# A change to a kernel

A Trainium2 kernel in raw Bass. Each change is traced through the code before it is run; then its result is given, and at the end why.

## The inputs

From the reference program:

~~~python
kernel_name = 'mk_cond_seq_d4_seqx_r8_df0d8f'
~~~

The reference program's inputs, by name, type and shape:

~~~text
x: float32 [8, 128, 128]
cond_1024: float32 [8, 128]
mask_BxS_ik0: int32 [8, 128]
L0_cond_wq: float32 [128, 128]
L0_cond_wk: float32 [32, 128]
L0_cond_wv: float32 [32, 128]
L0_cond_wo: float32 [128, 128]
L0_cond_w1: float32 [512, 128]
L0_cond_b1: float32 [512]
L0_cond_w2: float32 [128, 512]
L0_cond_b2: float32 [128]
L0_cond_wc: float32 [768, 128]
L0_cond_bc: float32 [768]
L1_cond_norm_g: float32 [128]
L1_cond_norm_b: float32 [128]
L1_cond_Wq: float32 [128, 128]
L1_cond_bq: float32 [128]
L1_cond_Wk: float32 [128, 128]
L1_cond_bk: float32 [128]
L1_cond_Wv: float32 [128, 128]
L1_cond_bv: float32 [128]
L1_cond_emb_W: float32 [128, 256]
L1_cond_emb_b: float32 [256]
L1_cond_sn_g: float32 [128]
L1_cond_sn_b: float32 [128]
L1_cond_out_W: float32 [128, 128]
L1_cond_out_b: float32 [128]
L2_cond_ln1_w: float32 [128]
L2_cond_ln1_b: float32 [128]
L2_cond_ln2_w: float32 [128]
L2_cond_ln2_b: float32 [128]
L2_cond_wq: float32 [128, 128]
L2_cond_bq: float32 [128]
L2_cond_wk: float32 [128, 128]
L2_cond_bk: float32 [128]
L2_cond_wv: float32 [128, 128]
L2_cond_bv: float32 [128]
L2_cond_wo: float32 [128, 128]
L2_cond_bo: float32 [128]
L2_cond_wt_attn: float32 [128, 256]
L2_cond_bt_attn: float32 [256]
L2_cond_wt_ffn: float32 [128, 256]
L2_cond_bt_ffn: float32 [256]
L2_cond_w1: float32 [128, 512]
L2_cond_b1: float32 [512]
L2_cond_w2: float32 [512, 128]
L2_cond_b2: float32 [128]
L3_cond_norm_w: float32 [128]
L3_cond_scale_w: float32 [128, 128]
L3_cond_scale_b: float32 [128]
L3_cond_shift_w: float32 [128, 128]
L3_cond_shift_b: float32 [128]
L3_cond_qkv_w: float32 [384, 128]
L3_cond_proj_w: float32 [128, 128]
L3_cond_proj_b: float32 [128]
L3_cond_mlp_w1: float32 [1024, 128]
L3_cond_mlp_b1: float32 [1024]
L3_cond_mlp_w2: float32 [128, 512]
L3_cond_mlp_b2: float32 [128]
~~~

## The kernel

This version passes the check below. Parts that the changes do not touch are left out, as marked.

~~~python
from contextlib import ExitStack
import concourse.bass as bass
from concourse import mybir
F32 = mybir.dt.float32
BF16 = mybir.dt.bfloat16
I32 = mybir.dt.int32
ALU = mybir.AluOpType
ACT = mybir.ActivationFunctionType
AX = mybir.AxisListType
B, T, D = 8, 128, 128
H, HD = 16, 8
GH = 4
NG = H // GH
U = 4
S = B // U
N = S * T
F = 512
FC = F // D
NATT = 3
NGROUPS = NATT * B * NG
NSEQ = NATT * B
MASKED = -1e30
WEIGHTS = [
    ("cond0", 6 * D), ("q0", D), ("k0", D), ("v0", D), ("o0", D), ("up0", F), ("down0", F),
    ("cond1", 2 * D), ("q1", D), ("k1", D), ("v1", D), ("o1", D),
# ... lines 26 to 28 left out
LOADS = [("cond0",), ("q0", "k0", "v0"), ("o0", "up0", "down0"), ("cond1", "q1", "k1", "v1", "o1"),
         ("cond2a", "cond2m", "q2", "k2", "v2", "o2"), ("up2", "down2"), ("cond3", "q3", "k3", "v3", "o3"),
         ("up3", "down3")]
VECTORS = [
# ... lines 33 to 35 left out
    ("bcond2a", 2), ("bcond2m", 2), ("bup2", FC), ("bdown2", 1),
    ("g3", 1), ("bcond3", 2), ("bo3", 1), ("bup3", 2 * FC), ("bdown3", 1),
]
CONST = 2 * D + GH + NG + S
NORMS = ["0a", "0m", "1a", "1s", "2a", "2m", "3a", "3m"]
EPS = 1e-5
EPS3 = 1e-6
def columns(items):
    at, out = 0, {}
    for name, n in items:
        out[name] = slice(at, at + n)
        at += n
    return out, at
WCOL, WTOTAL = columns(WEIGHTS)
VCOL, VTOTAL = columns(VECTORS)
def norm_steps(which, bank0, bank1):
    return [("stats", which, (bank0,)), ("normed", which, ()), ("turned", which, (bank1,))]
def plan():
    out = []
    def spread(u, first, step, steps):
        out.extend((first + i * step, u, *s) for i, s in enumerate(steps))
    for u in range(U):
        m = (u % 3,)
        first, step = [(-12, 1), (-11, 1), (-2, 1.5), (5, 1.5)][u]
# ... lines 60 to 79 left out
    for i, (_, u, kind, which, banks) in enumerate(out):
        if kind == "stats" and banks:
            upto = next(k for k, s in enumerate(out) if s[1:4] == (u, "normed", which))
            assert not any(set(s[4]) & set(banks) for s in out[i + 1:upto]), (u, which)
    return out
def build(nc, x_in, c_in, w_in, rows_in, mask_in, const_in, out):
    with ExitStack() as ctx:
        def sb(name, shape, dt=F32):
            return ctx.enter_context(nc.sbuf_tensor(name, shape, dt))
        def sem(name):
            return ctx.enter_context(nc.semaphore(name))
        def sems(name, n):
            return [sem(f"{name}{i}") for i in range(n)]
        w = sb("w", [128, WTOTAL])
        vec = sb("vec", [128, VTOTAL])
        rows = sb("rows", [128, 2, 1, D])
        mask_i = sb("mask_i", [128, B, T], I32)
        masked = sb("masked", [128, B, 1, T], BF16)
        first_row = sb("first_row", [128, T], BF16)
        const = sb("const", [128, CONST])
        ident = const[:, 0:D]
        blocks = const[:, D:2 * D]
        of_head = const[:, 2 * D:2 * D + GH]
        of_strip = const[:, 2 * D + GH:2 * D + GH + NG]
        minus_half = const[:, 2 * D + GH + NG:CONST]
        x_tok = sb("x_tok", [128, B, D])
        y_tok = sb("y_tok", [128, B, D])
        def per_unit(name, shape, n=U):
            tiles = [sb(f"{name}{i}", shape) for i in range(n)]
            return [tiles[u % n] for u in range(U)]
        xT = per_unit("xT", [128, S, T])
        xhat = per_unit("xhat", [128, S, D])
        hT = per_unit("hT", [128, S, T])
        qT = per_unit("qT", [128, S, T])
        kT = per_unit("kT", [128, S, T])
        q_strip = per_unit("q_strip", [128, S, NG, T])
        k_head = per_unit("k_head", [128, S, GH, T])
        v_pad = per_unit("v_pad", [128, S, H, 32])
        att = per_unit("att", [128, S, T])
        scaled = per_unit("scaled", [128, S, T], 2)
# ... lines 120 to 150 left out
        bq2_scaled = sb("bq2_scaled", [128, 1])
        bo2_full = sb("bo2_full", [128, 1])
        bup3_half = sb("bup3_half", [128, FC])
        probs = sb("probs", [128, 4, GH, T])
        probsT = sb("probsT", [128, 2, H, T])
        neg_max = sb("neg_max", [128, NGROUPS, GH])
        den = sb("den", [128, NSEQ, H])
        rden = sb("rden", [128, NSEQ, H, 1])
        rden_wide = sb("rden_wide", [128, 2, H, HD])
        rdenT = sb("rdenT", [128, 2, T])
        psum = [ctx.enter_context(nc.psum_tensor(f"ps{i}", [128, 512], F32)) for i in range(8)]
        ps_scores, ps_turned, ps_att, ps_dense = psum[0:2], psum[2:4], psum[4], psum[5:8]
        x_loaded, vec_loaded, const_loaded, row_loaded = sem("x_loaded"), sem("vec_loaded"), sem("const_loaded"), sem("row_loaded")
        w_loaded = sems("w_loaded", len(LOADS))
        stored = sem("stored")
        c_tanh_ready, silu_ready = sem("c_tanh_ready"), sem("silu_ready")
        cond_ready = sem("cond_ready")
        filled = sems("filled", 3)
        drained = sems("drained", 3)
        x_ready = sems("x_ready", U)
        var_ready, rstd_ready, xhat_ready = sems("var_ready", U), sems("rstd_ready", U), sems("xhat_ready", U)
        qk_ready = sems("qk_ready", U)
        lin_sub, lin_exp = sems("lin_sub", U), sems("lin_exp", U)
        lin_tanh, lin_silu = sems("lin_tanh", U), sems("lin_silu", U)
        gate_halves = sem("gate_halves")
        y_ready = sem("y_ready")
        scores_ready, max_ready, probs_ready = sem("scores_ready"), sem("max_ready"), sem("probs_ready")
        turned_ready, turned_read = sem("turned_ready"), sem("turned_read")
        rden_ready, att_ready, rdenT_ready, att_read = sem("rden_ready"), sem("att_ready"), sem("rdenT_ready"), sem("att_read")
        dve_own = sem("dve_own")
        STEPS = plan()
        FIRST, LAST = int(STEPS[0][0]) - 1, int(STEPS[-1][0]) + 2
        step_of = {(s[1], s[2], s[3]): s for s in STEPS}
        before, fills, drains, last_of = {}, {}, {}, {}
        n_fill, n_drain = [0, 0, 0], [0, 0, 0]
        SUMS = [("enter", 0), ("out", 0), ("down", 0), ("lin_out", 1), ("out", 2), ("down", 2), ("out", 3), ("down", 3)]
        BEFORE_NORM = {"0m": 2, "1a": 3, "2a": 4, "2m": 5, "3a": 6, "3m": 7}
# ... lines 188 to 196 left out
        gated_no = {s: i for i, s in enumerate(x for x in STEPS if x[2] == "gated")}
        def slots():
            for t in range(FIRST, LAST):
                yield t, [s for s in STEPS if int(s[0] - FIRST) + FIRST == t]
        def wait_done(eng, step, b):
            _, u, kind, arg, _ = step
            if (kind, arg) in SUMS:
                eng.wait_ge(x_ready[u], SUMS.index((kind, arg)) + 1)
            elif kind == "leave":
                eng.wait_ge(y_ready, u + 1)
            else:
                eng.wait_ge(drained[b], drains[step, b])
        def wait_written(eng, u, kind, arg):
            step = step_of[u, kind, arg]
            for b in step[4]:
                wait_done(eng, step, b)
        def wait_free(eng, step, b):
            if before[step, b] is not None:
                wait_done(eng, before[step, b], b)
        def wait_filled(eng, step, b):
            eng.wait_ge(filled[b], fills[step, b])
        def wait_weights(eng, name):
            eng.wait_ge(w_loaded[next(i for i, names in enumerate(LOADS) if name in names)], 16)
        def vcol(name, i=0):
            at = VCOL[name].start + i
            return vec[:, at:at + 1]
        def wcol(name, i=0):
            at = WCOL[name].start + i * D
            return w[:, at:at + D]
        def att_no(layer):
            return (0, 2, 3).index(layer)
        def group(g):
            a, r = divmod(g, B * NG)
            u, r = divmod(r, S * NG)
            return (0, 2, 3)[a], u, r // NG, r % NG
        def by_seq(tile):
            return tile.rearrange("p (s t) -> p s t", s=S)
        NO = {n: i for i, n in enumerate(NORMS)}
        block = ctx.enter_context(nc.Block())
        @block.sync
        def _(sp):
            sp.dma_start(vec[:, :], c_in).then_inc(vec_loaded, 16)
            sp.dma_start(x_tok[:, :, :], x_in.rearrange("b t d -> t b d")).then_inc(x_loaded, 16)
            for i in range(1, len(LOADS), 2):
                cols = slice(WCOL[LOADS[i][0]].start, WCOL[LOADS[i][-1]].stop)
                sp.dma_start(w[:, cols], w_in[:, cols]).then_inc(w_loaded[i], 16)
            for u in range(U):
                sp.wait_ge(y_ready, u + 1)
                sp.dma_start(out.rearrange("b t d -> t b d")[:, u * S:(u + 1) * S, :],
                             y_tok[:, u * S:(u + 1) * S, :]).then_inc(stored, 16)
            sp.wait_ge(stored, 16 * U)
        @block.gpsimd
        def _(pool):
            pool.dma_start(rows[:, :, :, :].rearrange("p a o d -> p (a o d)"), rows_in.partition_broadcast(128)).then_inc(row_loaded, 16)
            pool.dma_start(mask_i[:, :, :].rearrange("p b t -> p (b t)"), mask_in.partition_broadcast(128)).then_inc(row_loaded, 16)
            def power(u, which):
                pool.wait_ge(var_ready[u], NO[which] + 1)
                nc.gpsimd.tensor_tensor(rstd[:, u, :], base[:, u, :], minus_half, ALU.pow).then_inc(rstd_ready[u], 1)
            def operands(step):
                _, u, _, layer, (b,) = step
                wait_done(pool, step, b)
                for j in range(NG):
                    nc.gpsimd.tensor_scalar(q_strip[u][:, :, j, :], qT[u][:, :, :], of_strip[:, j:j + 1], 0.0,
                                            ALU.mult, ALU.add)
                for i in range(GH):
                    last = nc.gpsimd.tensor_scalar(k_head[u][:, :, i, :], kT[u][:, :, :], of_head[:, i:i + 1], 0.0,
                                                   ALU.mult, ALU.add)
                last.then_inc(qk_ready[u], 1)
            pool.wait_ge(const_loaded, 16)
            for t, steps in slots():
                for step in steps:
                    if step[2] == "stats":
                        power(step[1], step[3])
                    if step[2] == "lin_y":
                        power(step[1], "1s")
                    if step[2] == "qk":
                        operands(step)
        @block.scalar
        def _(act):
            cols = slice(WCOL[LOADS[0][0]].start, WCOL[LOADS[0][-1]].stop)
            act.dma_start(w[:, cols], w_in[:, cols]).then_inc(w_loaded[0], 16)
            act.dma_start(const[:, :], const_in).then_inc(const_loaded, 16)
            for i in range(2, len(LOADS), 2):
                cols = slice(WCOL[LOADS[i][0]].start, WCOL[LOADS[i][-1]].stop)
                act.dma_start(w[:, cols], w_in[:, cols]).then_inc(w_loaded[i], 16)
            act.wait_ge(vec_loaded, 16)
            nc.scalar.activation(c_tanh[:, :], vec[:, VCOL["c"]], ACT.Tanh, scale=0.5).then_inc(c_tanh_ready, 1)
            def exps(g):
                act.wait_ge(max_ready, g + 1)
                if g >= 4:
                    act.wait_ge(turned_ready, g - 3)
                for i in range(GH):
                    last = nc.scalar.activation(probs[:, g % 4, i, :], ps_scores[g % 2][:, i * T:(i + 1) * T], ACT.Exp,
                                                bias=neg_max[:, g, i:i + 1],
                                                accum_out=den[:, g // NG, GH * (g % NG) + i:GH * (g % NG) + i + 1])
                last.then_inc(probs_ready, 1)
            def inverse_sums(q):
                act.wait_ge(att_ready, q + 1)
                nc.scalar.activation(rdenT[:, q % 2, :], ps_att[:, T:2 * T], ACT.Copy).then_inc(rdenT_ready, 1)
            def dense(step):
                _, u, kind, arg, banks = step
                ps = [ps_dense[b] for b in banks]
                if kind == "enter":
                    wait_filled(act, step, banks[0])
                    nc.scalar.activation(xT[u][:, :, :], by_seq(ps[0][:, 0:N]), ACT.Copy).then_inc(x_ready[u], 1)
                if kind == "turned":
                    wait_filled(act, step, banks[0])
                    act.wait_ge(cond_ready, {"0": 1, "1": 2, "2": 4, "3": 5}[arg[0]])
                    for s in range(S):
                        i = S * u + s
                        last = nc.scalar.activation(hT[u][:, s, :], ps[0][:, s * T:(s + 1) * T], ACT.Identity,
                                                    scale=mod_a[:, NO[arg], i:i + 1], bias=mod_b[:, NO[arg], i:i + 1])
                    last.then_inc(drained[banks[0]], 1)
                    if arg == "1s":
                        wait_done(act, step, banks[0])
                        nc.scalar.activation(l_t[u][:, :, :], hT[u][:, :, :], ACT.Tanh).then_inc(lin_tanh[u], 1)
                if kind == "qk":
                    wait_filled(act, step, banks[0])
                    q, k = by_seq(ps[0][:, 0:N]), by_seq(ps[0][:, N:2 * N])
                    if arg == 2:
                        nc.scalar.activation(qT[u][:, :, :], q, ACT.Identity, scale=HD ** -0.5, bias=bq2_scaled[:, :])
                        last = nc.scalar.activation(kT[u][:, :, :], k, ACT.Identity, bias=vcol("bk2"))
                    else:
                        nc.scalar.activation(qT[u][:, :, :], q, ACT.Copy, scale=HD ** -0.5)
                        last = nc.scalar.activation(kT[u][:, :, :], k, ACT.Copy)
                    last.then_inc(drained[banks[0]], 1)
                if kind == "up":
                    for h in range(2):
                        wait_filled(act, step, banks[h])
                        for c in (2 * h, 2 * h + 1):
                            last = nc.scalar.activation(hid[u][:, c, :], ps[h][:, (c % 2) * N:(c % 2 + 1) * N], ACT.Gelu,
                                                        bias=vcol(f"bup{arg}", c))
                        last.then_inc(drained[banks[h]], 1)
                if kind == "gated":
                    n = gated_no[step]
                    wait_filled(act, step, banks[0])
                    if n >= 2:
                        prev = list(gated_no)[n - 2]
                        wait_done(act, prev, prev[4][0])
                    nc.scalar.activation(th[:, n % 2, :], ps[0][:, 0:N], ACT.Tanh, scale=0.5, bias=bup3_half[:, arg:arg + 1])
                    nc.scalar.activation(half[:, n % 2, :], ps[0][:, 0:N], ACT.Identity, scale=0.5,
                                         bias=bup3_half[:, arg:arg + 1]).then_inc(gate_halves, 1)
                if kind == "lin_qk":
                    act.wait_ge(lin_sub[u], 1)
                    nc.scalar.activation(l_e[u][:, 0, :, :], l_qs[u][:, :, :], ACT.Exp)
                    for s in range(S):
                        last = nc.scalar.activation(l_e[u][:, 1, s, :], l_k[u][:, s, :], ACT.Exp, bias=k_max[:, u, s:s + 1],
                                                    accum_out=k_sum[:, u, s:s + 1])
                    last.then_inc(lin_exp[u], 1)
                if kind == "lin_turn":
                    wait_filled(act, step, banks[0])
                    nc.scalar.activation(l_eT[u][:, :], ps[0][:, :], ACT.Copy).then_inc(drained[banks[0]], 1)
                if kind == "leave":
                    wait_filled(act, step, banks[0])
                    nc.scalar.activation(y_tok[:, u * S:(u + 1) * S, :], by_seq(ps[0][:, 0:N]), ACT.Copy).then_inc(y_ready, 1)
            for t, steps in slots():
                if 0 <= t < NGROUPS:
                    exps(t)
                if t >= 7 and (t - 7) % NG == 0 and (t - 7) // NG < NSEQ:
                    inverse_sums((t - 7) // NG)
                for step in steps:
                    dense(step)
        @block.vector
        def _(dve):
            own = [0]
            def link(ins):
                own[0] += 1
                ins.then_inc(dve_own, 1)
                dve.wait_ge(dve_own, own[0])
            for u in range(U):
                nc.vector.memset(v_pad[u][:, :, :, :], 0.0)
            link(nc.vector.memset(first_row[:, :], 0.0))
            nc.vector.memset(first_row[0:1, :], 1.0)
            dve.wait_ge(vec_loaded, 16)
            nc.vector.tensor_scalar(bq2_scaled[:, :], vcol("bq2"), HD ** -0.5, None, ALU.mult)
            nc.vector.tensor_scalar(bup3_half[:, :], vec[:, VCOL["bup3"].start:VCOL["bup3"].start + FC], 0.5, None, ALU.mult)
            link(nc.vector.tensor_scalar(c_half[:, :], vec[:, VCOL["c"]], 0.5, None, ALU.mult))
            dve.wait_ge(c_tanh_ready, 1)
            nc.vector.scalar_tensor_tensor(sil[:, :], c_tanh[:, :], 1.0, c_half[:, :], ALU.add, ALU.mult).then_inc(silu_ready, 1)
            def maxima(g):
                dve.wait_ge(scores_ready, g + 1)
                nc.vector.tensor_reduce(neg_max[:, g, :], ps_scores[g % 2][:, :].rearrange("p (h k) -> p h k", h=GH), AX.X,
                                        ALU.max, negate=True).then_inc(max_ready, 1)
            def turned_out(g):
                dve.wait_ge(turned_ready, g + 1)
                q = g // NG
                if q >= 2 and g % NG == 0:
                    dve.wait_ge(att_ready, q - 1)
                nc.vector.tensor_copy(probsT[:, q % 2, GH * (g % NG):GH * (g % NG + 1), :].rearrange("p h t -> p (h t)"),
                                      ps_turned[g % 2][:, :]).then_inc(turned_read, 1)
            def inverse(q):
                dve.wait_ge(probs_ready, NG * (q + 1))
                link(nc.vector.reciprocal(rden[:, q, :, 0], den[:, q, :]))
                if q >= 2:
                    dve.wait_ge(att_ready, q - 1)
                nc.vector.tensor_copy(rden_wide[:, q % 2, :, :], rden[:, q, :, :].broadcast_to([128, H, HD])).then_inc(rden_ready, 1)
            def normalise(q):
                _, u, s, _ = group(q * NG)
                dve.wait_ge(rdenT_ready, q + 1)
                nc.vector.tensor_tensor(att[u][:, s, :], ps_att[:, 0:T], rdenT[:, q % 2, :], ALU.mult).then_inc(att_read, 1)
            def statistics(u, which, src):
                for s in range(S):
# ... lines 399 to 403 left out
                if which[0] == "3":
                    link(nc.vector.tensor_tensor(base[:, u, :], mv[:, u, :, 0], mv[:, u, :, 0], ALU.mult))
                    link(nc.vector.tensor_tensor(base[:, u, :], base[:, u, :], mv[:, u, :, 1], ALU.add))
                    nc.vector.tensor_scalar(base[:, u, :], base[:, u, :], EPS3 * EPS3, None, ALU.max).then_inc(var_ready[u], 1)
                else:
                    nc.vector.tensor_scalar(base[:, u, :], mv[:, u, :, 1], EPS, None, ALU.add).then_inc(var_ready[u], 1)
            def row_source(u, which):
                if which == "0a":
                    return lambda s: x_tok[:, S * u + s, :]
                if which == "1s":
                    return lambda s: l_y[u][:, s, :]
                (b,) = step_of[u, "stats", which][4]
                return lambda s: ps_dense[b][:, s * T:(s + 1) * T]
            def add_scaled(step, name, gate):
                _, u, _, _, (b,) = step
                for s in range(S):
                    last = nc.vector.tensor_scalar(scaled[u][:, s, :], ps_dense[b][:, s * T:(s + 1) * T], vcol(name),
                                                   gate(S * u + s), ALU.add, ALU.mult)
                link(last)
                nc.vector.tensor_tensor(xT[u][:, :, :], xT[u][:, :, :], scaled[u][:, :, :], ALU.add).then_inc(x_ready[u], 1)
            def condition(step):
                _, _, _, arg, (b,) = step
                wait_filled(dve, step, b)
                ps = ps_dense[b]
                def plus_bias(first, n, name):
                    nc.vector.tensor_tensor(cnd[:, first:first + n, :], ps[:, 0:n * B].rearrange("p (i b) -> p i b", i=n),
                                            vec[:, VCOL[name]].rearrange("p (i o) -> p i o", o=1).broadcast_to([128, n, B]),
                                            ALU.add).then_inc(drained[b], 1)
                    wait_done(dve, step, b)
                def modulate(which, scale, shift, g, bias):
                    nc.vector.tensor_scalar(mod_a[:, NO[which], :], cnd[:, scale, :], 1.0, vcol(g), ALU.add, ALU.mult)
                    link(nc.vector.tensor_scalar(tmp[:, 0, :], cnd[:, scale, :], 1.0, vcol(bias), ALU.add, ALU.mult))
                    return nc.vector.tensor_tensor(mod_b[:, NO[which], :], tmp[:, 0, :], cnd[:, shift, :], ALU.add)
                if arg == "0":
                    plus_bias(0, 6, "bc0")
                    for which, i in (("0a", 0), ("0m", 3)):
                        nc.vector.tensor_scalar(mod_a[:, NO[which], :], cnd[:, i + 1, :], 1.0, None, ALU.add)
                        last = nc.vector.tensor_copy(mod_b[:, NO[which], :], cnd[:, i, :])
                    last.then_inc(cond_ready, 1)
                if arg == "1":
                    plus_bias(6, 2, "bcond1")
# ... lines 445 to 447 left out
                    for m in (mod_a, mod_b):
                        last = nc.vector.tensor_scalar(m[:, NO["1s"], :], m[:, NO["1s"], :], 0.5, None, ALU.mult)
                    last.then_inc(cond_ready, 1)
                if arg == "2a":
                    nc.vector.tensor_tensor(bo2_full[:, :], ps[:, 2 * B:2 * B + 1], vcol("bo2"), ALU.add)
                    plus_bias(8, 2, "bcond2a")
                    modulate("2a", 9, 8, "g2a", "b2a").then_inc(cond_ready, 1)
                if arg == "2m":
                    plus_bias(10, 2, "bcond2m")
                    modulate("2m", 11, 10, "g2m", "b2m").then_inc(cond_ready, 1)
                if arg == "3":
                    plus_bias(12, 2, "bcond3")
                    link(nc.vector.tensor_scalar(tmp[:, 1, :], cnd[:, 12, :], 1.0, 0.1, ALU.add, ALU.max))
                    for which in ("3a", "3m"):
                        nc.vector.tensor_scalar(mod_a[:, NO[which], :], tmp[:, 1, :], 10.0, vcol("g3"), ALU.min, ALU.mult)
                        last = nc.vector.tensor_copy(mod_b[:, NO[which], :], cnd[:, 13, :])
                    link(last)
                    dve.wait_ge(row_loaded, 32)
                    nc.vector.tensor_scalar(masked[:, :, 0, :], mask_i[:, :, :], 0.0, MASKED, ALU.is_equal, ALU.mult)\
                        .then_inc(cond_ready, 1)
            def dense(step):
                _, u, kind, arg, banks = step
                b = banks[0] if banks else None
# ... lines 471 to 517 left out
                if kind == "gated":
# ... lines 519 to 521 left out
                    nc.vector.scalar_tensor_tensor(hid[u][:, arg, :], ps[:, N:2 * N], vcol("bup3", FC + arg), silu_g[:, n % 2, :],
                                                   ALU.add, ALU.mult).then_inc(drained[b], 1)
                if kind == "lin_qk":
                    wait_filled(dve, step, b)
                    dve.wait_ge(row_loaded, 32)
                    nc.vector.tensor_tensor(l_q[u][:, :, :], by_seq(ps[:, 0:N]), rows[:, 0, :, :].broadcast_to([128, S, D]), ALU.add)
                    nc.vector.tensor_scalar(l_k[u][:, :, :], by_seq(ps[:, N:2 * N]), vcol("bk1"), None, ALU.add).then_inc(drained[b], 1)
                    wait_done(dve, step, b)
                    heads = l_q[u][:, :, :].rearrange("p s (h d) -> p (s h) d", d=HD)
                    nc.vector.tensor_reduce(k_max[:, u, :], l_k[u][:, :, :], AX.X, ALU.max, negate=True)
                    link(nc.vector.tensor_reduce(q_max[:, u, :], heads, AX.X, ALU.max, negate=True))
                    nc.vector.tensor_tensor(l_qs[u][:, :, :].rearrange("p s (h d) -> p (s h) d", d=HD), heads,
                                            q_max[:, u, :].rearrange("p (h o) -> p h o", o=1).broadcast_to([128, S * H, HD]),
                                            ALU.add).then_inc(lin_sub[u], 1)
                if kind == "lin_v":
                    wait_filled(dve, step, b)
# ... lines 538 to 550 left out
                if kind == "lin_y":
                    wait_filled(dve, step, b)
                    nc.vector.tensor_tensor(l_y[u][:, :, :].rearrange("p s (h d) -> p (s h) d", d=HD),
                                            ps[:, 0:N].rearrange("p (h d) -> p h d", d=HD),
                                            q_inv[:, u, :].rearrange("p (h o) -> p h o", o=1).broadcast_to([128, S * H, HD]),
                                            ALU.mult).then_inc(drained[b], 1)
                    wait_done(dve, step, b)
                    statistics(u, "1s", row_source(u, "1s"))
# ... lines 559 to 562 left out
            for t, steps in slots():
                if 0 <= t < NGROUPS:
                    maxima(t)
                if 2 <= t < NGROUPS + 2:
                    turned_out(t - 2)
                if t >= 5 and (t - 5) % NG == 0 and (t - 5) // NG < NSEQ:
                    inverse((t - 5) // NG)
                if t >= 7 and (t - 7) % NG == 0 and (t - 7) // NG < NSEQ:
                    normalise((t - 7) // NG)
                for step in steps:
                    dense(step)
        @block.tensor
        def _(pe):
            def scores(g):
                layer, u, s, j = group(g)
                if j == 0:
                    pe.wait_ge(qk_ready[u], att_no(layer) + 1)
                if g >= 2:
                    pe.wait_ge(probs_ready, g - 1)
                ps = ps_scores[g % 2]
                last = nc.tensor.matmul(ps[:, :], q_strip[u][:, s, j, :], k_head[u][:, s, :, :].rearrange("p h t -> p (h t)"),
                                        start=True, stop=layer != 3)
                if layer == 3:
                    pe.wait_ge(cond_ready, 5)
                    last = nc.tensor.matmul(ps[:, :].rearrange("p (h t) -> p h t", h=GH), first_row[:, :],
                                            masked[:, S * u + s, :, :].broadcast_to([128, GH, T]), start=False, stop=True)
                last.then_inc(scores_ready, 1)
            def turn(g):
                pe.wait_ge(probs_ready, g + 1)
                if g >= 2:
                    pe.wait_ge(turned_read, g - 1)
                for i in range(GH):
                    last = nc.tensor.transpose(ps_turned[g % 2][:, i * T:(i + 1) * T], probs[:, g % 4, i, :], ident)
                last.then_inc(turned_ready, 1)
            def values(q):
                layer, u, s, _ = group(q * NG)
                pe.wait_ge(turned_read, NG * (q + 1))
                wait_written(pe, u, "v", layer)
                if q >= 1:
                    pe.wait_ge(att_read, q)
                for i in range(GH):
                    for j in range(NG):
                        h = GH * j + i
                        nc.tensor.matmul(ps_att[32 * j:32 * j + 32, 0:T], v_pad[u][:, s, h, :], probsT[:, q % 2, h, :],
                                         start=i == 0, stop=i == GH - 1)
                pe.wait_ge(rden_ready, q + 1)
                nc.tensor.transpose(ps_att[:, T:2 * T], rden_wide[:, q % 2, :, :].rearrange("p h d -> p (h d)"), ident)\
                    .then_inc(att_ready, 1)
            def dense(step):
# ... lines 612 to 617 left out
                h_flat = flat(hT[u][:, :, :])
                def mm(out, lhsT, rhs, start=True, stop=True):
                    return nc.tensor.matmul(out, lhsT, rhs, start=start, stop=stop)
                if kind == "cond":
# ... lines 622 to 630 left out
                if kind == "enter":
                    pe.wait_ge(x_loaded, 16)
                    pe.wait_ge(const_loaded, 16)
                    for s in range(S):
                        last = nc.tensor.transpose(ps[:, s * T:(s + 1) * T], x_tok[:, S * u + s, :], ident)
# ... lines 636 to 641 left out
                if kind == "turned":
                    if arg in ("0a", "1s"):
                        pe.wait_ge(xhat_ready[u], 1 if arg == "0a" else 2)
                    else:
                        wait_written(pe, u, "stats", arg)
# ... lines 647 to 658 left out
                if kind == "out":
                    pe.wait_ge(att_read, B * att_no(arg) + S * (u + 1))
                    wait_weights(pe, f"o{arg}")
                    mm(ps[:, 0:N], wcol(f"o{arg}"), flat(att[u][:, :, :])).then_inc(filled[b], 1)
# ... lines 663 to 713 left out
            for t, steps in slots():
                if 0 <= t < NGROUPS:
                    scores(t)
                if 2 <= t < NGROUPS + 2:
                    turn(t - 2)
                if t >= 6 and (t - 6) % NG == 0 and (t - 6) // NG < NSEQ:
                    values((t - 6) // NG)
                for step in steps:
                    dense(step)
def kernel(**inputs):
    import numpy as np
    import concourse.bacc as bacc
    from concourse.bass_utils import run_bass_kernel_spmd
    def arr(name):
        return np.asarray(inputs[name])
    def cols(name):
        return arr(name).reshape(-1, 128).T
    def chunked(m):
        return m.reshape(-1, 128, m.shape[1]).transpose(1, 0, 2).reshape(128, -1)
    def per_query_head(m):
        return np.repeat(m.reshape(HD // 2, HD, D), GH, axis=0).reshape(D, D)
    qkv3 = arr("L3_cond_qkv_w")
    weights = {
        "cond0": arr("L0_cond_wc").T, "q0": arr("L0_cond_wq").T, "k0": per_query_head(arr("L0_cond_wk")).T,
        "v0": per_query_head(arr("L0_cond_wv")).T, "o0": arr("L0_cond_wo").T, "up0": arr("L0_cond_w1").T,
        "down0": chunked(arr("L0_cond_w2").T),
        "cond1": arr("L1_cond_emb_W"), "q1": arr("L1_cond_Wq"), "k1": arr("L1_cond_Wk"), "v1": arr("L1_cond_Wv"),
        "o1": arr("L1_cond_out_W"),
        "cond2a": arr("L2_cond_wt_attn"), "cond2m": arr("L2_cond_wt_ffn"), "q2": arr("L2_cond_wq"), "k2": arr("L2_cond_wk"),
        "v2": arr("L2_cond_wv"), "o2": arr("L2_cond_wo"), "up2": arr("L2_cond_w1"), "down2": chunked(arr("L2_cond_w2")),
        "cond3": np.concatenate([arr("L3_cond_scale_w").T, arr("L3_cond_shift_w").T], axis=1),
        "q3": qkv3[0:D].T, "k3": qkv3[D:2 * D].T, "v3": qkv3[2 * D:].T, "o3": arr("L3_cond_proj_w").T,
        "up3": arr("L3_cond_mlp_w1").T, "down3": chunked(arr("L3_cond_mlp_w2").T),
    }
    vectors = {
        "c": arr("cond_1024").T, "bc0": cols("L0_cond_bc"), "bup0": cols("L0_cond_b1"), "bdown0": cols("L0_cond_b2"),
        "g1": cols("L1_cond_norm_g"), "b1": cols("L1_cond_norm_b"), "bk1": cols("L1_cond_bk"), "bcond1": cols("L1_cond_emb_b"),
        "gs1": cols("L1_cond_sn_g"), "bs1": cols("L1_cond_sn_b"), "bo1": cols("L1_cond_out_b"),
        "g2a": cols("L2_cond_ln1_w"), "b2a": cols("L2_cond_ln1_b"), "g2m": cols("L2_cond_ln2_w"), "b2m": cols("L2_cond_ln2_b"),
        "bq2": cols("L2_cond_bq"), "bk2": cols("L2_cond_bk"), "bv2": cols("L2_cond_bv"), "bo2": cols("L2_cond_bo"),
        "bcond2a": cols("L2_cond_bt_attn"), "bcond2m": cols("L2_cond_bt_ffn"), "bup2": cols("L2_cond_b1"),
        "bdown2": cols("L2_cond_b2"), "g3": cols("L3_cond_norm_w"),
        "bcond3": np.concatenate([cols("L3_cond_scale_b"), cols("L3_cond_shift_b")], axis=1),
        "bo3": cols("L3_cond_proj_b"), "bup3": cols("L3_cond_mlp_b1"), "bdown3": cols("L3_cond_mlp_b2"),
    }
    head = np.arange(D) // HD
    const = np.concatenate([
        np.eye(D), head[:, None] == head[None, :], head[:, None] % GH == np.arange(GH)[None, :],
        head[:, None] // GH == np.arange(NG)[None, :], np.full((D, S), -0.5),
    ], axis=1).astype(np.float32)
    arrays = {
        "x": np.ascontiguousarray(arr("x")),
        "vectors": np.ascontiguousarray(np.concatenate([vectors[n] for n, _ in VECTORS], axis=1)),
        "weights": np.ascontiguousarray(np.concatenate([weights[n] for n, _ in WEIGHTS], axis=1)),
        "row_biases": np.concatenate([arr("L1_cond_bq"), arr("L1_cond_bv")]),
        "mask": np.ascontiguousarray(arr("mask_BxS_ik0")).reshape(-1),
        "constants": const,
    }
    nc = bacc.Bacc("TRN2", target_bir_lowering=False, num_devices=1)
    args = [nc.dram_tensor(n, a.shape, mybir.dt.from_np(a.dtype), kind="ExternalInput").ap() for n, a in arrays.items()]
    out = nc.dram_tensor("out", (B, T, D), F32, kind="ExternalOutput").ap()
    build(nc, *args, out)
    r = run_bass_kernel_spmd(nc, [arrays], core_ids=[0])
    return r.results[0]["out"]
~~~

## The check

Each version is built for the chip and then run in the instruction-level simulator with its race detector on. The run must end, and the outputs must be finite and agree with the reference within bounds. A version can fail by a data race, a semaphore race, a deadlock, NaN or inf, wrong values, a read of memory that it has not written, or a refusal by the build. The simulator fills memory that was never written with NaN and refuses most reads of bytes that still belong to an earlier tile. The race detector takes semaphore waits and drains, with what follows from them, as order. Queue order serves between TensorE's matmuls and transposes, except in the row-tile case below; on another engine it does not order a compute instruction's write after an earlier compute instruction's read, whatever the distance. It also counts as data races, when nothing orders them, two engines on one PSUM bank and 32-partition quadrant, reads included; two matmuls from different row tiles of one tiling mode into one bank and quadrant; and two Pool instructions in which different Q7 cores both read or both write the same 16 partitions, the cores being counted from each operand's start partition. A wait on an engine's compute instruction covers its earlier compute instructions. Most reads of SBUF or PSUM bytes last written under another tensor's name are refused, padding included.

## Change 1, to the kernel above

~~~diff
--- before.py
+++ after.py
@@ -2,7 +2,7 @@
 import concourse.bass as bass
 from concourse import mybir
 F32 = mybir.dt.float32
-BF16 = mybir.dt.bfloat16
+F32R = mybir.dt.float32r
 I32 = mybir.dt.int32
 ALU = mybir.AluOpType
 ACT = mybir.ActivationFunctionType
@@ -19,7 +19,13 @@
 NATT = 3
 NGROUPS = NATT * B * NG
 NSEQ = NATT * B
-MASKED = -1e30
+NSC, NTU = 3, 1
+LAG = 2
+TERMS = 3
+PARTS = 16 * 2 * TERMS
+STACKING = 16 * 2 * GH
+MASK_ROW = HD * TERMS
+MASKED = -2.0 ** 100
 WEIGHTS = [
     ("cond0", 6 * D), ("q0", D), ("k0", D), ("v0", D), ("o0", D), ("up0", F), ("down0", F),
     ("cond1", 2 * D), ("q1", D), ("k1", D), ("v1", D), ("o1", D),
@@ -36,7 +42,7 @@
     ("bcond2a", 2), ("bcond2m", 2), ("bup2", FC), ("bdown2", 1),
     ("g3", 1), ("bcond3", 2), ("bo3", 1), ("bup3", 2 * FC), ("bdown3", 1),
 ]
-CONST = 2 * D + GH + NG + S
+CONST = 2 * D + 1 + S
 NORMS = ["0a", "0m", "1a", "1s", "2a", "2m", "3a", "3m"]
 EPS = 1e-5
 EPS3 = 1e-6
@@ -82,7 +88,7 @@
             upto = next(k for k, s in enumerate(out) if s[1:4] == (u, "normed", which))
             assert not any(set(s[4]) & set(banks) for s in out[i + 1:upto]), (u, which)
     return out
-def build(nc, x_in, c_in, w_in, rows_in, mask_in, const_in, out):
+def build(nc, x_in, c_in, w_in, rows_in, mask_in, const_in, parts, out):
     with ExitStack() as ctx:
         def sb(name, shape, dt=F32):
             return ctx.enter_context(nc.sbuf_tensor(name, shape, dt))
@@ -94,26 +100,25 @@
         vec = sb("vec", [128, VTOTAL])
         rows = sb("rows", [128, 2, 1, D])
         mask_i = sb("mask_i", [128, B, T], I32)
-        masked = sb("masked", [128, B, 1, T], BF16)
-        first_row = sb("first_row", [128, T], BF16)
+        masked = sb("masked", [128, B, 1, T], F32R)
         const = sb("const", [128, CONST])
         ident = const[:, 0:D]
         blocks = const[:, D:2 * D]
-        of_head = const[:, 2 * D:2 * D + GH]
-        of_strip = const[:, 2 * D + GH:2 * D + GH + NG]
-        minus_half = const[:, 2 * D + GH + NG:CONST]
+        of_mask_row = const[:, 2 * D:2 * D + 1]
+        minus_half = const[:, 2 * D + 1:CONST]
         x_tok = sb("x_tok", [128, B, D])
         y_tok = sb("y_tok", [128, B, D])
-        def per_unit(name, shape, n=U):
-            tiles = [sb(f"{name}{i}", shape) for i in range(n)]
+        def per_unit(name, shape, n=U, dt=F32):
+            tiles = [sb(f"{name}{i}", shape, dt) for i in range(n)]
             return [tiles[u % n] for u in range(U)]
         xT = per_unit("xT", [128, S, T])
         xhat = per_unit("xhat", [128, S, D])
         hT = per_unit("hT", [128, S, T])
-        qT = per_unit("qT", [128, S, T])
-        kT = per_unit("kT", [128, S, T])
-        q_strip = per_unit("q_strip", [128, S, NG, T])
-        k_head = per_unit("k_head", [128, S, GH, T])
+        qkT = per_unit("qkT", [128, 2, S, T], 2)
+        qk_high = per_unit("qk_high", [128, 2, N], 2, F32R)
+        qk_low = per_unit("qk_low", [128, 2, N], 2, F32R)
+        q_stack = per_unit("q_stack", [128, NG, N], 2, F32R)
+        k_stack = per_unit("k_stack", [128, NG, GH, N], 2, F32R)
         v_pad = per_unit("v_pad", [128, S, H, 32])
         att = per_unit("att", [128, S, T])
         scaled = per_unit("scaled", [128, S, T], 2)
@@ -159,7 +164,7 @@
         rden_wide = sb("rden_wide", [128, 2, H, HD])
         rdenT = sb("rdenT", [128, 2, T])
         psum = [ctx.enter_context(nc.psum_tensor(f"ps{i}", [128, 512], F32)) for i in range(8)]
-        ps_scores, ps_turned, ps_att, ps_dense = psum[0:2], psum[2:4], psum[4], psum[5:8]
+        ps_scores, ps_turned, ps_att, ps_dense = psum[0:NSC], psum[NSC:NSC + NTU], psum[4], psum[5:8]
         x_loaded, vec_loaded, const_loaded, row_loaded = sem("x_loaded"), sem("vec_loaded"), sem("const_loaded"), sem("row_loaded")
         w_loaded = sems("w_loaded", len(LOADS))
         stored = sem("stored")
@@ -169,7 +174,9 @@
         drained = sems("drained", 3)
         x_ready = sems("x_ready", U)
         var_ready, rstd_ready, xhat_ready = sems("var_ready", U), sems("rstd_ready", U), sems("xhat_ready", U)
-        qk_ready = sems("qk_ready", U)
+        split_high, split_low = sem("split_high"), sem("split_low")
+        parts_stored, stacked, mask_ready, mask_stacked = sem("parts_stored"), sem("stacked"), sem("mask_ready"), sem("mask_stacked")
+        stacks_cleared, ones_ready = sem("stacks_cleared"), sem("ones_ready")
         lin_sub, lin_exp = sems("lin_sub", U), sems("lin_exp", U)
         lin_tanh, lin_silu = sems("lin_tanh", U), sems("lin_silu", U)
         gate_halves = sem("gate_halves")
@@ -229,6 +236,9 @@
             a, r = divmod(g, B * NG)
             u, r = divmod(r, S * NG)
             return (0, 2, 3)[a], u, r // NG, r % NG
+        def done(t, after):
+            q, r = divmod(t - after, NG)
+            return q if r == 0 and 0 <= q < NSEQ else None
         def by_seq(tile):
             return tile.rearrange("p (s t) -> p s t", s=S)
         NO = {n: i for i, n in enumerate(NORMS)}
@@ -240,10 +250,42 @@
             for i in range(1, len(LOADS), 2):
                 cols = slice(WCOL[LOADS[i][0]].start, WCOL[LOADS[i][-1]].stop)
                 sp.dma_start(w[:, cols], w_in[:, cols]).then_inc(w_loaded[i], 16)
-            for u in range(U):
-                sp.wait_ge(y_ready, u + 1)
-                sp.dma_start(out.rearrange("b t d -> t b d")[:, u * S:(u + 1) * S, :],
-                             y_tok[:, u * S:(u + 1) * S, :]).then_inc(stored, 16)
+            def stack(u, layer):
+                n = U * att_no(layer) + u
+                scratch = parts[n % 2]
+                high, low = qk_high[u][:, :, :].bitcast(F32), qk_low[u][:, :, :].bitcast(F32)
+                if n >= 2:
+                    sp.wait_ge(stacked, STACKING * (n - 1))
+                sp.wait_ge(split_high, n + 1)
+                for first, a, t in ((high, 0, 0), (high, 1, 0), (high, 0, 1), (high, 1, 2)):
+                    sp.dma_start(scratch[a, :, t, :], first[:, a, :]).then_inc(parts_stored, 16)
+                sp.wait_ge(split_low, n + 1)
+                for a, t in ((0, 2), (1, 1)):
+                    sp.dma_start(scratch[a, :, t, :], low[:, a, :]).then_inc(parts_stored, 16)
+                if n < 2:
+                    sp.wait_ge(stacks_cleared, 1)
+                else:
+                    sp.wait_ge(scores_ready, S * NG * (n - 1))
+                sp.wait_ge(parts_stored, PARTS * (n + 1))
+                rows_of = scratch.rearrange("a (j i d) t n -> a i (d t) j n", j=NG, i=GH)
+                for i in range(GH):
+                    strip = slice(32 * i, 32 * i + HD * TERMS)
+                    sp.dma_start(k_stack[u][strip, :, i, :].bitcast(F32), rows_of[1, i]).then_inc(stacked, 16)
+                    sp.dma_start(q_stack[u][strip, :, :].bitcast(F32), rows_of[0, i]).then_inc(stacked, 16)
+                if layer == 3:
+                    sp.wait_ge(mask_ready, 1)
+                    for j in range(NG):
+                        sp.dma_start(k_stack[u][MASK_ROW:MASK_ROW + 1, j, :, :].bitcast(F32),
+                                     masked[MASK_ROW:MASK_ROW + 1, S * u:S * (u + 1), 0, :].rearrange("p s t -> p (s t)")
+                                     .rearrange("p (o n) -> p o n", o=1).broadcast_to([1, GH, N]).bitcast(F32)).then_inc(mask_stacked, 16)
+            for _, steps in slots():
+                for _, u, kind, arg, _ in steps:
+                    if kind == "qk":
+                        stack(u, arg)
+                    if kind == "leave":
+                        sp.wait_ge(y_ready, u + 1)
+                        sp.dma_start(out.rearrange("b t d -> t b d")[:, u * S:(u + 1) * S, :],
+                                     y_tok[:, u * S:(u + 1) * S, :]).then_inc(stored, 16)
             sp.wait_ge(stored, 16 * U)
         @block.gpsimd
         def _(pool):
@@ -252,16 +294,17 @@
             def power(u, which):
                 pool.wait_ge(var_ready[u], NO[which] + 1)
                 nc.gpsimd.tensor_tensor(rstd[:, u, :], base[:, u, :], minus_half, ALU.pow).then_inc(rstd_ready[u], 1)
-            def operands(step):
+            def split(step):
                 _, u, _, layer, (b,) = step
+                n = U * att_no(layer) + u
+                if n >= 2:
+                    pool.wait_ge(parts_stored, PARTS * (n - 1))
                 wait_done(pool, step, b)
-                for j in range(NG):
-                    nc.gpsimd.tensor_scalar(q_strip[u][:, :, j, :], qT[u][:, :, :], of_strip[:, j:j + 1], 0.0,
-                                            ALU.mult, ALU.add)
-                for i in range(GH):
-                    last = nc.gpsimd.tensor_scalar(k_head[u][:, :, i, :], kT[u][:, :, :], of_head[:, i:i + 1], 0.0,
-                                                   ALU.mult, ALU.add)
-                last.then_inc(qk_ready[u], 1)
+                both = qkT[u][:, :, :, :].rearrange("p a s t -> p a (s t)")
+                nc.gpsimd.tensor_copy(qk_high[u][:, :, :], both).then_inc(split_high, 1)
+                pool.wait_ge(split_high, n + 1)
+                nc.gpsimd.tensor_tensor(qk_low[u][:, :, :], both, qk_high[u][:, :, :].bitcast(F32), ALU.subtract)\
+                    .then_inc(split_low, 1)
             pool.wait_ge(const_loaded, 16)
             for t, steps in slots():
                 for step in steps:
@@ -270,7 +313,7 @@
                     if step[2] == "lin_y":
                         power(step[1], "1s")
                     if step[2] == "qk":
-                        operands(step)
+                        split(step)
         @block.scalar
         def _(act):
             cols = slice(WCOL[LOADS[0][0]].start, WCOL[LOADS[0][-1]].stop)
@@ -286,7 +329,7 @@
                 if g >= 4:
                     act.wait_ge(turned_ready, g - 3)
                 for i in range(GH):
-                    last = nc.scalar.activation(probs[:, g % 4, i, :], ps_scores[g % 2][:, i * T:(i + 1) * T], ACT.Exp,
+                    last = nc.scalar.activation(probs[:, g % 4, i, :], ps_scores[g % NSC][:, i * T:(i + 1) * T], ACT.Exp,
                                                 bias=neg_max[:, g, i:i + 1],
                                                 accum_out=den[:, g // NG, GH * (g % NG) + i:GH * (g % NG) + i + 1])
                 last.then_inc(probs_ready, 1)
@@ -311,14 +354,17 @@
                         wait_done(act, step, banks[0])
                         nc.scalar.activation(l_t[u][:, :, :], hT[u][:, :, :], ACT.Tanh).then_inc(lin_tanh[u], 1)
                 if kind == "qk":
+                    n = U * att_no(arg) + u
+                    if n >= 2:
+                        act.wait_ge(split_low, n - 1)
                     wait_filled(act, step, banks[0])
                     q, k = by_seq(ps[0][:, 0:N]), by_seq(ps[0][:, N:2 * N])
                     if arg == 2:
-                        nc.scalar.activation(qT[u][:, :, :], q, ACT.Identity, scale=HD ** -0.5, bias=bq2_scaled[:, :])
-                        last = nc.scalar.activation(kT[u][:, :, :], k, ACT.Identity, bias=vcol("bk2"))
+                        nc.scalar.activation(qkT[u][:, 0, :, :], q, ACT.Identity, scale=HD ** -0.5, bias=bq2_scaled[:, :])
+                        last = nc.scalar.activation(qkT[u][:, 1, :, :], k, ACT.Identity, bias=vcol("bk2"))
                     else:
-                        nc.scalar.activation(qT[u][:, :, :], q, ACT.Copy, scale=HD ** -0.5)
-                        last = nc.scalar.activation(kT[u][:, :, :], k, ACT.Copy)
+                        nc.scalar.activation(qkT[u][:, 0, :, :], q, ACT.Copy, scale=HD ** -0.5)
+                        last = nc.scalar.activation(qkT[u][:, 1, :, :], k, ACT.Copy)
                     last.then_inc(drained[banks[0]], 1)
                 if kind == "up":
                     for h in range(2):
@@ -352,8 +398,8 @@
             for t, steps in slots():
                 if 0 <= t < NGROUPS:
                     exps(t)
-                if t >= 7 and (t - 7) % NG == 0 and (t - 7) // NG < NSEQ:
-                    inverse_sums((t - 7) // NG)
+                if done(t, LAG + 5) is not None:
+                    inverse_sums(done(t, LAG + 5))
                 for step in steps:
                     dense(step)
         @block.vector
@@ -365,8 +411,12 @@
                 dve.wait_ge(dve_own, own[0])
             for u in range(U):
                 nc.vector.memset(v_pad[u][:, :, :, :], 0.0)
-            link(nc.vector.memset(first_row[:, :], 0.0))
-            nc.vector.memset(first_row[0:1, :], 1.0)
+            for u in range(2):
+                nc.vector.memset(k_stack[u][:, :, :, :].bitcast(F32), 0.0)
+            dve.wait_ge(const_loaded, 16)
+            for u in range(2):
+                last = nc.vector.tensor_copy(q_stack[u][:, :, :], of_mask_row.rearrange("p (a o) -> p a o", a=1).broadcast_to([128, NG, N]))
+            last.then_inc(stacks_cleared, 1)
             dve.wait_ge(vec_loaded, 16)
             nc.vector.tensor_scalar(bq2_scaled[:, :], vcol("bq2"), HD ** -0.5, None, ALU.mult)
             nc.vector.tensor_scalar(bup3_half[:, :], vec[:, VCOL["bup3"].start:VCOL["bup3"].start + FC], 0.5, None, ALU.mult)
@@ -375,7 +425,7 @@
             nc.vector.scalar_tensor_tensor(sil[:, :], c_tanh[:, :], 1.0, c_half[:, :], ALU.add, ALU.mult).then_inc(silu_ready, 1)
             def maxima(g):
                 dve.wait_ge(scores_ready, g + 1)
-                nc.vector.tensor_reduce(neg_max[:, g, :], ps_scores[g % 2][:, :].rearrange("p (h k) -> p h k", h=GH), AX.X,
+                nc.vector.tensor_reduce(neg_max[:, g, :], ps_scores[g % NSC][:, :].rearrange("p (h k) -> p h k", h=GH), AX.X,
                                         ALU.max, negate=True).then_inc(max_ready, 1)
             def turned_out(g):
                 dve.wait_ge(turned_ready, g + 1)
@@ -383,7 +433,7 @@
                 if q >= 2 and g % NG == 0:
                     dve.wait_ge(att_ready, q - 1)
                 nc.vector.tensor_copy(probsT[:, q % 2, GH * (g % NG):GH * (g % NG + 1), :].rearrange("p h t -> p (h t)"),
-                                      ps_turned[g % 2][:, :]).then_inc(turned_read, 1)
+                                      ps_turned[g % NTU][:, :]).then_inc(turned_read, 1)
             def inverse(q):
                 dve.wait_ge(probs_ready, NG * (q + 1))
                 link(nc.vector.reciprocal(rden[:, q, :, 0], den[:, q, :]))
@@ -461,10 +511,10 @@
                     for which in ("3a", "3m"):
                         nc.vector.tensor_scalar(mod_a[:, NO[which], :], tmp[:, 1, :], 10.0, vcol("g3"), ALU.min, ALU.mult)
                         last = nc.vector.tensor_copy(mod_b[:, NO[which], :], cnd[:, 13, :])
-                    link(last)
+                    last.then_inc(cond_ready, 1)
                     dve.wait_ge(row_loaded, 32)
                     nc.vector.tensor_scalar(masked[:, :, 0, :], mask_i[:, :, :], 0.0, MASKED, ALU.is_equal, ALU.mult)\
-                        .then_inc(cond_ready, 1)
+                        .then_inc(mask_ready, 1)
             def dense(step):
                 _, u, kind, arg, banks = step
                 b = banks[0] if banks else None
@@ -563,36 +613,34 @@
             for t, steps in slots():
                 if 0 <= t < NGROUPS:
                     maxima(t)
-                if 2 <= t < NGROUPS + 2:
-                    turned_out(t - 2)
-                if t >= 5 and (t - 5) % NG == 0 and (t - 5) // NG < NSEQ:
-                    inverse((t - 5) // NG)
-                if t >= 7 and (t - 7) % NG == 0 and (t - 7) // NG < NSEQ:
-                    normalise((t - 7) // NG)
+                if LAG <= t < NGROUPS + LAG:
+                    turned_out(t - LAG)
+                if done(t, LAG + 3) is not None:
+                    inverse(done(t, LAG + 3))
+                if done(t, LAG + 5) is not None:
+                    normalise(done(t, LAG + 5))
                 for step in steps:
                     dense(step)
         @block.tensor
         def _(pe):
             def scores(g):
                 layer, u, s, j = group(g)
-                if j == 0:
-                    pe.wait_ge(qk_ready[u], att_no(layer) + 1)
-                if g >= 2:
-                    pe.wait_ge(probs_ready, g - 1)
-                ps = ps_scores[g % 2]
-                last = nc.tensor.matmul(ps[:, :], q_strip[u][:, s, j, :], k_head[u][:, s, :, :].rearrange("p h t -> p (h t)"),
-                                        start=True, stop=layer != 3)
-                if layer == 3:
-                    pe.wait_ge(cond_ready, 5)
-                    last = nc.tensor.matmul(ps[:, :].rearrange("p (h t) -> p h t", h=GH), first_row[:, :],
-                                            masked[:, S * u + s, :, :].broadcast_to([128, GH, T]), start=False, stop=True)
+                if j == 0 and s == 0:
+                    pe.wait_ge(stacked, STACKING * (U * att_no(layer) + u + 1))
+                    if layer == 3:
+                        pe.wait_ge(mask_stacked, 16 * NG * (u + 1))
+                if g >= NSC:
+                    pe.wait_ge(probs_ready, g - NSC + 1)
+                ps = ps_scores[g % NSC]
+                last = nc.tensor.matmul(ps[:, :], q_stack[u][:, j, s * T:(s + 1) * T], k_stack[u][:, j, :, s * T:(s + 1) * T],
+                                        start=True, stop=True)
                 last.then_inc(scores_ready, 1)
             def turn(g):
                 pe.wait_ge(probs_ready, g + 1)
-                if g >= 2:
-                    pe.wait_ge(turned_read, g - 1)
+                if g >= NTU:
+                    pe.wait_ge(turned_read, g - NTU + 1)
                 for i in range(GH):
-                    last = nc.tensor.transpose(ps_turned[g % 2][:, i * T:(i + 1) * T], probs[:, g % 4, i, :], ident)
+                    last = nc.tensor.transpose(ps_turned[g % NTU][:, i * T:(i + 1) * T], probs[:, g % 4, i, :], ident)
                 last.then_inc(turned_ready, 1)
             def values(q):
                 layer, u, s, _ = group(q * NG)
@@ -714,10 +762,10 @@
             for t, steps in slots():
                 if 0 <= t < NGROUPS:
                     scores(t)
-                if 2 <= t < NGROUPS + 2:
-                    turn(t - 2)
-                if t >= 6 and (t - 6) % NG == 0 and (t - 6) // NG < NSEQ:
-                    values((t - 6) // NG)
+                if LAG <= t < NGROUPS + LAG:
+                    turn(t - LAG)
+                if done(t, LAG + 4) is not None:
+                    values(done(t, LAG + 4))
                 for step in steps:
                     dense(step)
 def kernel(**inputs):
@@ -758,8 +806,7 @@
     }
     head = np.arange(D) // HD
     const = np.concatenate([
-        np.eye(D), head[:, None] == head[None, :], head[:, None] % GH == np.arange(GH)[None, :],
-        head[:, None] // GH == np.arange(NG)[None, :], np.full((D, S), -0.5),
+        np.eye(D), head[:, None] == head[None, :], np.arange(D)[:, None] == MASK_ROW, np.full((D, S), -0.5),
     ], axis=1).astype(np.float32)
     arrays = {
         "x": np.ascontiguousarray(arr("x")),
@@ -772,6 +819,7 @@
     nc = bacc.Bacc("TRN2", target_bir_lowering=False, num_devices=1)
     args = [nc.dram_tensor(n, a.shape, mybir.dt.from_np(a.dtype), kind="ExternalInput").ap() for n, a in arrays.items()]
     out = nc.dram_tensor("out", (B, T, D), F32, kind="ExternalOutput").ap()
-    build(nc, *args, out)
+    parts = nc.dram_tensor("parts", (2, 2, D, TERMS, N), F32, kind="Internal").ap()
+    build(nc, *args, parts, out)
     r = run_bass_kernel_spmd(nc, [arrays], core_ids=[0])
     return r.results[0]["out"]
~~~

### Trace

**Step 1. Hunks in order.**
- Constants: `NSC, NTU = 3, 1`, `LAG = 2`, `TERMS = 3`, `PARTS = 96`, `STACKING = 128`, `MASK_ROW = 24`, `MASKED = -2**100`. CONST now holds one mask-row column and the -0.5 columns.
- `build` takes a DRAM tensor `parts` (2, 2, 128, 3, 256).
- SBUF: `qT`, `kT`, `q_strip`, `k_head` and `first_row` go. `qkT`, `qk_high`, `qk_low`, `q_stack` and `k_stack` come, two copies each. `masked` becomes float32r.
- PSUM: scores use banks 0-2, turned uses bank 3.
- Semaphores: `qk_ready` goes; `split_high`, `split_low`, `parts_stored`, `stacked`, `mask_ready`, `mask_stacked` and `stacks_cleared` come. `ones_ready` is unused.
- SP: `stack` per `qk` step; output stores move to `leave` steps.
- Pool: `split` replaces `operands`. ACT: `qkT` and a wait on `split_low`.
- DVE: clears the stacks; `cond_ready` and `mask_ready` are separated; slots are written with `done` and `LAG`.
- PE: one matmul per group from the stacks.
- Host: new constant columns, `parts` as Internal.

**Step 2. Are the stack contents right?** `rows_of` splits channels as (j i d), with head 4j+i, and merges (d t) with strides 768 and 256, a single stride of 256. Strip i gets partitions 32i to 32i+23. Terms for q are high, high, low; for k they are high, low, high. The contraction therefore gives hh + hl + lh. `k_stack` is nonzero only where the strip equals the head index, since the memset clears the rest. Each DMA is [24, 4, 256] on both sides. Partition 24 of `q_stack` is 1 from `of_mask_row` and lies outside every strip; `k_stack` there is 0 until layer 3. The values agree.

**Step 3. Who writes before the first read?** For n = 0 and 1 SP waits `stacks_cleared`, whose increment sits on the last `q_stack` copy; the `k_stack` memsets are earlier on DVE and are covered. The DVE copies wait `const_loaded`. `masked` is covered by `mask_ready`. Does moving `cond_ready` lose anything? It is now on the last `mod_b` copy, which covers the earlier `mod_a` writes, so ACT still gets five increments.

**Step 4. PSUM rings.** For g = 3, `scores` waits `probs_ready >= 1`, so exp of group 0 has left bank 0, and exp came after `max_ready`. For g = 95 it waits 93, group 92, the same bank 2. `turn(1)` waits `turned_read >= 1`, and `turned_out(0)` comes one slot earlier on DVE, so no cycle forms. `done(t, 5)`, `done(t, 6)` and `done(t, 7)` reproduce the old slots.

**Step 5. Split buffers.** ACT at n = 2 waits `split_low >= 1`, so the first `qkT` copy is free. Pool at n = 2 waits `parts_stored >= 96`. Could unit 1's stores fill that 96? SP issues unit 1's stores only after `sp.wait_ge(parts_stored, PARTS * (n + 1))` with n = 0, the full count of 96. Unit n's six stores thus land before unit n+1's start, and `parts_stored` is unambiguous. The subtraction waits `split_high >= n + 1`, so the low part reads a finished high part.

**Step 6. Does `stacked` have the same property?** Each `stack` issues eight DMAs of +16, 128 in all. PE waits `stacked >= 128 * (n + 1)`. For n = 0 it waits 128.

SP then runs `stack` for n = 1. Its waits before the stacking DMAs are `split_high >= 2`, `split_low >= 2`, `stacks_cleared >= 1` and `parts_stored >= 192`. None asks for `stacked >= 128`. Does something do so indirectly? `split_high` 2 comes from Pool after ACT drained unit 1's `qk`. For u = 0 and 1 the starts are -12 and -11 with step 1, so both units' early steps sit close together. The exact `qk` slots are in the left-out plan. If unit 1's `qk` falls before slot 0, no `exps` precedes it on ACT and no scores precede it on PE, so nothing ties it to unit 0's stacking.

Thus no wait for n = 0's full count of `stacked` stands between the eight DMAs of n = 0 and those of n = 1 on one semaphore. Seven complete DMAs of unit 0 plus one of unit 1 make 128.

**Step 7. Does the later period close it?** For n = 5, the stacking DMAs wait `scores_ready >= 8 * 4 = 32`, units 0 to 3. The start of `stack(5)` waits `stacked >= 128 * 4 = 512`, also units 0 to 3. Unit 4's stacking is not named. PE's wait for unit 4 is 640, which increments of unit 5 can help to meet unless the slot of unit 5's `qk` brings other order. The scratch reuse has the same weakness: `sp.wait_ge(stacked, STACKING * (n - 1))` at n = 2 wants unit 0's 128, while unit 1's DMAs have been issued.

**Step 8. Is SP queue order enough?** All sixteen DMAs are issued from SP. The Trainium skill's DMA page states that completion is not FIFO per issuing engine, and that two in-flight DMAs sharing a semaphore can satisfy a wait with the later one's increments. So issue order does not close the question. The base kernel's `w_loaded` has one semaphore per load, and `row_loaded` is waited only at its total of 32; neither relies on a partial count.

**Step 9. `mask_stacked`.** In layer 3 each unit issues four DMAs, 64 in all. PE waits `16 * NG * (u + 1)`. No SP wait names `mask_stacked`, so units 0 and 1 can mix there too.

**Step 10. Remaining places.** Could SP stall in a cycle? `stack(2)` waits for the eight scores of unit 0, which need only stacks already issued; output stores follow slot order. The growth in SBUF is 52 KiB against 40 KiB removed, plus 2 KiB for `masked`; the total cannot be formed from the printed lines. Operands reach DMA as F32 on both sides through `bitcast`, so SP asks for no cast. Pool touches no PSUM. The Trainium skill does not say whether a float32r operand filled by DMA is refused.

**Step 11. Weighing.** Values, rings and buffer reuse hold on the intended order. The weak point is `stacked`: PE and SP wait at partial totals with no wait for the earlier unit's full count of `stacked` between two units' DMAs, beginning with units 0 and 1. If the checker took one queue's completions as ordered, the version would pass; by the stated rule they are not. The forecast is a semaphore race at the `stacked` wait, with the scratch or stack data hazard as its consequence.

Verdict before the run: it fails with a semaphore race (chance of passing: 33 in 100).

### Result

The version failed with a semaphore race.

~~~text
SemaphoreRace: SP (I-86) increments semaphore 141:stacked from 128 to 144 and is not ordered after PE (I-2748)'s wait for it >= 128, which can be met by SP (I-68) (incremented it to 16), SP (I-69) (incremented it to 32), SP (I-70) (incremented it to 48), SP (I-71) (incremented it to 64), SP (I-72) (incremented it to 80), SP (I-73) (incremented it to 96), SP (I-74) (incremented it to 112), SP (I-75) (incremented it to 128) and also by SP (I-69) (incremented it to 32), SP (I-70) (incremented it to 48), SP (I-71) (incremented it to 64), SP (I-72) (incremented it to 80), SP (I-73) (incremented it to 96), SP (I-74) (incremented it to 112), SP (I-75) (incremented it to 128) and this update: on hardware the wait may pass after either.
~~~

## Trying a fix

Step 6 found it: PE's `stacked >= 128` wants I-68 to I-75, the eight unit-0 DMAs, but I-86 of unit 1 can replace I-68. Step 9 names the same slip in `mask_stacked`. Each stack copy needs its own semaphore for both; step 7's scratch wait follows suit.

~~~diff
--- before.py
+++ after.py
@@ -176,5 +176,6 @@
         var_ready, rstd_ready, xhat_ready = sems("var_ready", U), sems("rstd_ready", U), sems("xhat_ready", U)
         split_high, split_low = sem("split_high"), sem("split_low")
-        parts_stored, stacked, mask_ready, mask_stacked = sem("parts_stored"), sem("stacked"), sem("mask_ready"), sem("mask_stacked")
+        parts_stored, mask_ready = sem("parts_stored"), sem("mask_ready")
+        stacked, mask_stacked = sems("stacked", 2), sems("mask_stacked", 2)
         stacks_cleared, ones_ready = sem("stacks_cleared"), sem("ones_ready")
         lin_sub, lin_exp = sems("lin_sub", U), sems("lin_exp", U)
@@ -256,5 +257,5 @@
                 high, low = qk_high[u][:, :, :].bitcast(F32), qk_low[u][:, :, :].bitcast(F32)
                 if n >= 2:
-                    sp.wait_ge(stacked, STACKING * (n - 1))
+                    sp.wait_ge(stacked[n % 2], STACKING * (n // 2))
                 sp.wait_ge(split_high, n + 1)
                 for first, a, t in ((high, 0, 0), (high, 1, 0), (high, 0, 1), (high, 1, 2)):
@@ -271,6 +272,6 @@
                 for i in range(GH):
                     strip = slice(32 * i, 32 * i + HD * TERMS)
-                    sp.dma_start(k_stack[u][strip, :, i, :].bitcast(F32), rows_of[1, i]).then_inc(stacked, 16)
-                    sp.dma_start(q_stack[u][strip, :, :].bitcast(F32), rows_of[0, i]).then_inc(stacked, 16)
+                    sp.dma_start(k_stack[u][strip, :, i, :].bitcast(F32), rows_of[1, i]).then_inc(stacked[n % 2], 16)
+                    sp.dma_start(q_stack[u][strip, :, :].bitcast(F32), rows_of[0, i]).then_inc(stacked[n % 2], 16)
                 if layer == 3:
                     sp.wait_ge(mask_ready, 1)
@@ -278,5 +279,5 @@
                         sp.dma_start(k_stack[u][MASK_ROW:MASK_ROW + 1, j, :, :].bitcast(F32),
                                      masked[MASK_ROW:MASK_ROW + 1, S * u:S * (u + 1), 0, :].rearrange("p s t -> p (s t)")
-                                     .rearrange("p (o n) -> p o n", o=1).broadcast_to([1, GH, N]).bitcast(F32)).then_inc(mask_stacked, 16)
+                                     .rearrange("p (o n) -> p o n", o=1).broadcast_to([1, GH, N]).bitcast(F32)).then_inc(mask_stacked[u % 2], 16)
             for _, steps in slots():
                 for _, u, kind, arg, _ in steps:
@@ -627,7 +628,8 @@
                 layer, u, s, j = group(g)
                 if j == 0 and s == 0:
-                    pe.wait_ge(stacked, STACKING * (U * att_no(layer) + u + 1))
+                    n = U * att_no(layer) + u
+                    pe.wait_ge(stacked[n % 2], STACKING * (n // 2 + 1))
                     if layer == 3:
-                        pe.wait_ge(mask_stacked, 16 * NG * (u + 1))
+                        pe.wait_ge(mask_stacked[u % 2], 16 * NG * (u // 2 + 1))
                 if g >= NSC:
                     pe.wait_ge(probs_ready, g - NSC + 1)
~~~

On each parity, `stack(n)` first waits for the full count of `stack(n - 2)`, so PE's and SP's partial totals name only finished stacks. The mask DMAs of units 2 and 3 follow `scores_ready`, hence PE's earlier mask wait. `parts_stored` was already safe. The patch adds two semaphores and no space. The remaining risk is a fault that the race hid, such as a float32r value error or a slot-order deadlock in left-out lines; passing is likely. Chance of passing: 80 in 100.

The patched version passed the check.

The run confirms that with `stacked` and `mask_stacked` split by parity the version passes, float32r values and slot order included; it was not run on a chip. The patch cures the fault for `stacked`: no wait, DMA or overlap is given up. The `mask_stacked` hunk was not tested alone, so the tries' "same slip" there is not shown: layer 3's slots are left out. That I-86 belongs to unit 1 rests on the `qk` order in the left-out `plan`.

## Why change 1 failed

For a `>=` wait on a count of DMA increments, an increment that it did not count is safe only if ordered after the wait or after the increments that it counted. Before the change, PE waited there for `qk_ready[u]`, which Pool raised once per softmax attention layer, so that wait counted no DMA completion. The Trainium skill's DMA page reports stale reads on trn2 from two in-flight DMAs sharing a semaphore; whether this pair would harm a chip is not shown, and this kernel was not run on one.

The trace in hindsight. Step 6 decided it, with "None asks for `stacked >= 128`"; the mixture that it describes is the one in the message.

Step 6 left the `qk` slots of the left-out `plan` open; the message settles that nothing orders the pair. Step 7's wait of 640 and step 9's `mask_stacked` remain dependent on those slots and were not tested alone. Step 9 states its mixture without that condition, and a missing SP wait alone does not prove it. Step 7's scratch wait for 128 at n = 2 has the same weakness, given that unit 1's `stack` comes before unit 2's.

The patched version has none of these mixtures: for n of 2 or more, SP waits for the full `stacked` count of n - 2 and for its scores before the stacking and mask DMAs of n. Step 5 rightly cleared `parts_stored`, which the patched version leaves as one semaphore: SP waits for each full 96 before the next unit's stores. The float32r question that step 10 left open is settled for this check by the passing run.

To carry over. When a change makes several batches of DMAs count on one semaphore and an engine waits for a partial total, check that the next batch is issued only after the earlier batch's full count or after that wait; issue order on one queue alone does not put the later batch's completions after the earlier batch's.
